# A change to a kernel

A Trainium2 kernel in raw Bass. Each change is traced through the code before it is run; then its result is given, and at the end why.

## The inputs

From the reference program:

~~~python
kernel_name = 'mk_macaron_d1_jaxref_r8_ad4abf'
_drawn_inputs = setup_inputs
def setup_inputs(seed: int=0):
    np.random.seed(seed)
    _w = jnp.asarray
    def _L0_attn_setup():
        import jax, jax.numpy as jnp
        import numpy as np
        B, N, D = (4, 512, 128)
        EPS = 1e-05
        key = jax.random.key(seed)
        kx, kq, kk, kv, ka, kg, ko = jax.random.split(key, 7)
        s = D ** (-0.5)
        return {'x': jax.random.normal(kx, (B, N, D), dtype=jnp.float32), 'gamma': jnp.ones((D,), dtype=jnp.float32), 'wq': jax.random.normal(kq, (D, D), dtype=jnp.float32) * s, 'wk': jax.random.normal(kk, (D, D), dtype=jnp.float32) * s, 'wv': jax.random.normal(kv, (D, D), dtype=jnp.float32) * s, 'wa': jax.random.normal(ka, (D, 2 * D), dtype=jnp.float32) * s, 'wg': jax.random.normal(kg, (D, D), dtype=jnp.float32) * s, 'wo': jax.random.normal(ko, (D, D), dtype=jnp.float32) * s}
    _L0_attn_in = _L0_attn_setup()
    def _L0_ffn_setup():
        import jax, jax.numpy as jnp
        import numpy as np
        B, S, D, E, H = (2, 128, 128, 16, 256)
        TOP_K = 2
        TEMP = 1.0
        key = jax.random.key(seed)
        ks = jax.random.split(key, 4)
        sc_d = 1.0 / np.sqrt(D)
        sc_h = 1.0 / np.sqrt(H)
        return {'x': jax.random.normal(ks[0], (B, S, D), dtype=jnp.float32), 'Wr': jax.random.normal(ks[1], (D, E), dtype=jnp.float32) * sc_d, 'br': jnp.zeros((E,), dtype=jnp.float32), 'W1': jax.random.normal(ks[2], (E, D, H), dtype=jnp.float32) * sc_d, 'b1': jnp.zeros((E, H), dtype=jnp.float32), 'W2': jax.random.normal(ks[3], (E, H, D), dtype=jnp.float32) * sc_h, 'b2': jnp.zeros((E, D), dtype=jnp.float32)}
    _L0_ffn_in = _L0_ffn_setup()
    _d = {'L0_attn_x': _L0_attn_in['x'], 'L0_attn_gamma': _L0_attn_in['gamma'], 'L0_attn_wq': _L0_attn_in['wq'], 'L0_attn_wk': _L0_attn_in['wk'], 'L0_attn_wv': _L0_attn_in['wv'], 'L0_attn_wa': _L0_attn_in['wa'], 'L0_attn_wg': _L0_attn_in['wg'], 'L0_attn_wo': _L0_attn_in['wo'], 'L0_ffn_Wr': _L0_ffn_in['Wr'], 'L0_ffn_br': _L0_ffn_in['br'], 'L0_ffn_W1': _L0_ffn_in['W1'], 'L0_ffn_b1': _L0_ffn_in['b1'], 'L0_ffn_W2': _L0_ffn_in['W2'], 'L0_ffn_b2': _L0_ffn_in['b2']}
    _x0 = _d['L0_attn_x']
    _d['L0_attn_x'] = jax.random.normal(jax.random.fold_in(jax.random.key(seed), 1), (32, 256, 128), dtype=_x0.dtype)
    del _x0
    return _d
def setup_inputs(seed=0):
    import zlib
    import numpy as np
    out = dict(_drawn_inputs(seed))
    spreads = {'L0_attn_gamma': (1.0, 0.2),
     'L0_ffn_br': (0.0, 0.1),
     'L0_ffn_b1': (0.0, 0.1),
     'L0_ffn_b2': (0.0, 0.1)}
    factors = {}
    for name, (base, spread) in spreads.items():
        noise = np.random.default_rng([zlib.crc32(name.encode()), seed]).standard_normal(out[name].shape)
        drawn = base * np.exp(spread * noise) if base else spread * noise
        out[name] = jnp.asarray(drawn.astype(out[name].dtype))
    for name, factor in factors.items():
        out[name] = (out[name] * factor).astype(out[name].dtype)
    return out
~~~

## The kernel

This version passes the check below. Parts that the changes do not touch are left out, as marked.

~~~python
import concourse.bass as bass
from concourse import mybir
from contextlib import ExitStack
P = 128
D = 128
B, N = 32, 256
E, H = 16, 256
G = 4
T = B * N // G // P
C = N // T
BG = B // G
NT = 2 * T + E
NP = NT // 2
SLOTS = 4
XBUF = 3
EPS = 1e-5
TINY = 1e-18
ORDER = [("N", (0, 0), None), ("R", 0, 0), ("K", 0, 0), ("N", (0, 1), None), ("R", 0, 1), ("K", 0, 1), ("E", 0, 0),
         ("N", (0, 2), None), ("R", 0, 2), ("G", 0, 0), ("K", 0, 2), ("E", 0, 1), ("C", 0, 0),
         ("N", (0, 3), 0), ("R", 0, 3), ("T", 0), ("G", 0, 1), ("K", 0, 3), ("A", 0), ("C", 0, 1), ("A1", 0), ("E", 0, 2),
         ("A2", 0), ("A3", 0),
         ("N", (1, 0), 1), ("R", 1, 0), ("T", 1), ("G", 0, 2), ("K", 1, 0), ("A", 1), ("C", 0, 2), ("A1", 1), ("E", 0, 3),
         ("A2", 1), ("A3", 1),
         ("N", (1, 1), 2), ("R", 1, 1), ("T", 2), ("G", 0, 3), ("K", 1, 1), ("A", 2), ("C", 0, 3), ("A1", 2), ("E", 1, 0),
         ("A2", 2), ("A3", 2),
         ("N", (1, 2), 3), ("R", 1, 2), ("T", 3), ("G", 1, 0), ("K", 1, 2), ("A", 3), ("C", 1, 0), ("A1", 3), ("E", 1, 1),
         ("A2", 3), ("A3", 3),
         ("N", (1, 3), None), ("R", 1, 3), ("G", 1, 1), ("K", 1, 3), ("E", 1, 2), ("C", 1, 1), ("E", 1, 3),
         ("G", 1, 2), ("C", 1, 2), ("G", 1, 3), ("C", 1, 3)]
def build(nc, x, gamma, wq, wk, wv, wa, wg, wo, wr, br, w1, b1, w2, b2, out):
    f32, bf16, i32, u32 = mybir.dt.float32, mybir.dt.bfloat16, mybir.dt.int32, mybir.dt.uint32
    ALU = mybir.AluOpType
    ACT = mybir.ActivationFunctionType
    AX = mybir.AxisListType
    ds = bass.ds
    add, sub, mult = ALU.add, ALU.subtract, ALU.mult
    x_v = x.rearrange("(g b) (c l) d -> g (b c) l d", g=G, l=T)
    out_v = out.rearrange("(g b) (c l) d -> g (b c) l d", g=G, l=T)
    rows_in = [nc.dram_tensor(f"rows_in{g}", (NT * P, D), f32, kind="Internal").ap() for g in range(G)]
    rows_out = [nc.dram_tensor(f"rows_out{g}", (NT * P, D), f32, kind="Internal").ap() for g in range(G)]
    up_weights = nc.dram_tensor("up_weights", (E, D, H + 2), f32, kind="Internal").ap()
    bias2_parts = nc.dram_tensor("bias2_parts", (3, E, D), bf16, kind="Internal").ap()
    kind_no = {}
    psum_before = {}
    seen, last = {}, None
    for st in ORDER:
        kind_no[st] = seen.get(st[0], 0)
        seen[st[0]] = kind_no[st] + 1
        psum_before[st] = last
        if st[0] in ("R", "A", "E", "A3"):
            last = st
    with ExitStack() as ctx:
        def sb(name, shape, dt):
            return ctx.enter_context(nc.sbuf_tensor(name, shape, dt))
        def sem(name):
            return ctx.enter_context(nc.semaphore(name))
        X = sb("X", [P, G, T, D], f32)
        XL = sb("XL", [P, XBUF, T, D], f32)
        WUP = sb("WUP", [P, SLOTS, 2, H + 2], f32)
        W2 = sb("W2", [P, E * H], f32)
        B2R = sb("B2R", [3, E * D], bf16)
        WA = sb("WA", [P, 6, D], f32)
        WO = sb("WO", [P, D], f32)
        WR = sb("WR", [P, E], f32)
        BR = sb("BR", [P, E], f32)
        GM = sb("GM", [P, 1], f32)
        GS = sb("GS", [P, 1], f32)
        ident = sb("ident", [P, P], f32)
        onesf = sb("onesf", [P, P], f32)
        before = sb("before", [P, P], bf16)
# ... lines 71 to 74 left out
        IDX = sb("IDX", [P, G, T, 2], u32)
        WGT = sb("WGT", [P, G, 2, T], f32)
# ... lines 77 to 79 left out
        m2 = sb("m2", [P, 2 * T], f32)
# ... lines 81 to 83 left out
        rs = sb("rs", [P, 2 * T], f32)
        na = sb("na", [P, 2 * T], f32)
        nb = sb("nb", [P, 2 * T], f32)
        XT = sb("XT", [P, T * D], f32)
        LG = sb("LG", [P, T, E], f32)
        MX = sb("MX", [P, T, 8], f32)
        IX = sb("IX", [P, T, 8], u32)
        IXF = sb("IXF", [P, T, 2], f32)
# ... lines 92 to 112 left out
        qg = sb("qg", [P, T * P], f32)
        S = sb("S", [P, T, 4, P], f32)
        scratch = sb("scratch", [P, 1024], f32)
        S_flat = S[:].rearrange("p l f c -> p (l f c)")
        W = T * P
        tmp = [S_flat[:, i * W:(i + 1) * W] for i in range(4)]
        XN = kv[:].rearrange("p (l d) -> p l d", l=T)
        Y = XT[:, 0:4 * P].rearrange("p (f b c) -> p f b c", f=4, b=BG)
        zeros = kv[:]
        b2f = S_flat[0:E, 0:D]
        b2p = S_flat[0:E, 1024:2048].bitcast(bf16)[:, 0:3 * D].rearrange("e (k h) -> e k h", k=3)
        hot = scratch[:, 0:512].rearrange("p (k t e) -> p k t e", k=2, t=T)
        sel = scratch[:, 512:1024].rearrange("p (k t e) -> p k t e", k=2, t=T)
        tcmp = scratch[0:1, 0:NT * E].rearrange("p (t e) -> p t e", t=NT)
        t1 = scratch[:, 0:512].rearrange("p (f c) -> p f c", f=4)
        t2 = scratch[:, 512:1024].rearrange("p (f c) -> p f c", f=4)
        ps = [ctx.enter_context(nc.psum_tensor(f"bank{i}", [P, 512], f32)) for i in range(8)]
        x_in = [sem(f"x_in{g}") for g in range(G)]
        zeroed = [sem(f"zeroed{g}") for g in range(G)]
        w_in, down_in, up_put = sem("w_in"), sem("down_in"), sem("up_put")
        bias_in, parts_out, bias_rows = sem("bias_in"), sem("parts_out"), sem("bias_rows")
        consts, zero_ready, parts_ready = sem("consts"), sem("zero_ready"), sem("parts_ready")
        dve_chain, pool_chain = sem("dve_chain"), sem("pool_chain")
        rank_read, x_added, gs_ready = sem("rank_read"), sem("x_added"), sem("gs_ready")
        xl_ready, xt_ps, xt_sb, logits_ps = sem("xl_ready"), sem("xt_ps"), sem("xt_sb"), sem("logits_ps")
        gap_ready, gap_exp, mask_ready, rank_ps, rows_ready = (sem("gap_ready"), sem("gap_exp"), sem("mask_ready"),
                                                             sem("rank_ps"), sem("rows_ready"))
        scattered = [sem(f"scattered{i}") for i in range(XBUF)]
        logits_read = sem("logits_read")
        xs_in = [sem(f"xs_in{i}") for i in range(2)]
        eo_out = [sem(f"eo_out{i}") for i in range(2)]
        up_in = [sem(f"up_in{i}") for i in range(SLOTS)]
        xsT_ps, xsT_sb, hid_ps, hid_sb = sem("xsT_ps"), sem("xsT_sb"), sem("hid_ps"), sem("hid_sb")
        eo_ps, eo_sb = sem("eo_ps"), sem("eo_sb")
        got_in = [sem(f"got_in{i}") for i in range(4)]
        combined = sem("combined")
        xn_ready, xnT_ps, xnT_sb = sem("xn_ready"), sem("xnT_ps"), sem("xnT_sb")
        proj_ps, proj_act, proj_dve = sem("proj_ps"), sem("proj_act"), sem("proj_dve")
        r2_ready, r_ready, log_ready, inv_ready = sem("r2_ready"), sem("r_ready"), sem("log_ready"), sem("inv_ready")
        m_ready, sg_ready = sem("m_ready"), sem("sg_ready")
        y_ready, wo_ps, stored = sem("y_ready"), sem("wo_ps"), sem("stored")
        block = ctx.enter_context(nc.Block())
        small_weights, down_weights, up_parts = 9 * 16, 2 * 16, 3 * 16
        @block.sync
        def _(sp):
            sp.dma_start(X[:, 0, :, :], x_v[0]).then_inc(x_in[0], 16)
            sp.dma_start(b2f, b2).then_inc(bias_in, 16)
            sp.dma_start(WR[:], wr).then_inc(w_in, 16)
            sp.dma_start(BR[:], br.partition_broadcast(P)).then_inc(w_in, 16)
            sp.dma_start(GM[:], gamma.rearrange("(d o) -> d o", o=1)).then_inc(w_in, 16)
# ... lines 163 to 167 left out
            for c in range(2):
                sp.dma_start(up_weights[:, :, H + c:H + c + 1],
                             b1[:, c * P:(c + 1) * P].rearrange("e (p o) -> e p o", o=1),
                             allow_slow_non_contiguous=True).then_inc(up_put, 16)
            sp.dma_start(X[:, 1, :, :], x_v[1]).then_inc(x_in[1], 16)
            sp.wait_ge(zero_ready, 1)
# ... lines 174 to 188 left out
            def experts(n, f, g):
                rn = kind_no[("R", f, g)]
                def load_rows(d, old=True):
                    if old:
                        sp.wait_ge(xsT_ps, n * NP - 2 + d * 2)
                def load_weights(d, v, old=True):
                    words = sp.value_load(TE4[0:1, g, ds(d, 1)], min_val=0, max_val=E ** 4 - 1)
                    for h in range(2):
                        u = 2 * v + h
                        if old:
                            sp.wait_ge(hid_sb, n * NP + (h - 3) + d * 2)
                        for a in range(2):
                            e = (words // E ** (2 * h + a)) % E if 2 * h + a < 3 else words // E ** 3
                            sp.dma_start(WUP[:, u, a, :],
                                         up_weights[ds(e, 1), :, :].rearrange("o d h -> (o d) h")).then_inc(up_in[u], 16)
                def rows(d, v):
                    sp.dma_start(xs[:, v, :, :],
                                 rows_in[g][ds(d * 4 * P, 4 * P), :].rearrange("(q p) d -> p q d", p=P)).then_inc(xs_in[v], 16)
                sp.wait_ge(rows_ready, rn + 1)
                load_weights(0, 0, n > 0)
                sp.wait_ge(scattered[rn % XBUF], 16 * 2 * T * (rn // XBUF + 1))
                for d in range(2):
                    load_rows(d, n > 0)
                    rows(d, d)
                load_weights(1, 1, n > 0)
                with sp.Fori(1, NP // SLOTS) as q:
                    for v in range(2):
                        load_rows(q * 2 + v)
                        rows(q * 2 + v, v)
                        load_weights(q * 2 + v, v)
# ... lines 219 to 235 left out
        def _(pool):
            chain = [0]
            def link(ins):
                chain[0] += 1
                ins.then_inc(pool_chain, 1)
                pool.wait_ge(pool_chain, chain[0])
            pool.memset(zeros, 0.0).then_inc(zero_ready, 1)
            pool.memset(ones[:], 1.0)
            link(pool.memset(onesf[:], 1.0))
            pool.affine_select(out=ident[:], in_=onesf[:], compare_op=ALU.is_equal, fill=0.0, base=0,
                               pattern=[[-1, P]], channel_multiplier=1)
            pool.affine_select(out=before[:], in_=onesf[:], compare_op=ALU.is_gt, fill=0.0, base=0,
                               pattern=[[1, P]], channel_multiplier=-1)
            link(pool.iota(iota_i[:], [[1, NT]], base=0, channel_multiplier=0))
            link(pool.memset(keep[:], 1.0))
            pool.memset(keep[:, :, 0:1], 0.0)
            pool.tensor_copy(iota_f[:], iota_i[:]).then_inc(consts, 1)
            def scatter(n, f, g):
                pool.wait_ge(rows_ready, n + 1)
                pool.wait_ge(zeroed[g], 16 * (NT // T))
                for j in range(T):
                    for k in range(2):
                        pool.indirect_dma_start(rows_in[g], bass.IndirectOffsetOnAxis(IDX[:, g, j, k:k + 1], 0),
                                                XL[:, n % XBUF, j, :], None).then_inc(scattered[n % XBUF], 16)
            def gather(n, en, f, g):
                for u in range(2):
                    pool.wait_ge(eo_out[u], 16 * (NP // SLOTS) * (en + 1))
                if n > 0:
                    pool.wait_ge(combined, n * 4)
                for j in range(T):
                    for k in range(2):
                        pool.indirect_dma_start(got[:, j, k, :], None, rows_out[g],
                                                bass.IndirectOffsetOnAxis(IDX[:, g, j, k:k + 1], 0)).then_inc(got_in[j // 4], 16)
            for st in ORDER:
                if st[0] == "K":
                    scatter(kind_no[st], st[1], st[2])
                if st[0] == "G":
                    gather(kind_no[st], kind_no[("E",) + st[1:]], st[1], st[2])
        @block.scalar
        def _(act):
            def route(n):
                for i in range(4):
                    act.wait_ge(xt_ps, 4 * n + i + 1)
                    act.activation(XT[:, i * 512:(i + 1) * 512], ps[i][:], ACT.Copy).then_inc(xt_sb, 1)
            def weigh(n):
                act.wait_ge(gap_ready, n + 1)
                act.activation(gexp[:], gap[:], ACT.Exp).then_inc(gap_exp, 1)
            def experts(n, g):
                at = n * NP
                def gelu(m, v, u):
                    act.wait_ge(hid_ps, at + m + 1)
                    for k in range(4):
                        ins = act.activation(hidT[:, v, k * P:(k + 1) * P], ps[2 + v][:, k * P:(k + 1) * P], ACT.Gelu,
                                             bias=WUP[:, u, k // 2, H + k % 2:H + k % 2 + 1])
                    ins.then_inc(hid_sb, 1)
                def move_eo(m, u, q=None):
                    act.wait_ge(eo_ps, at + m + 1)
                    if q is not None and u % 2 == 0:
                        act.wait_ge(eo_out[u // 2], 16 * (n * (NP // SLOTS) + q))
                    act.activation(eo[:, u // 2, u % 2 * 2:u % 2 * 2 + 2, :].rearrange("p a b -> p (a b)"),
                                   ps[6 + u % 2][:, 0:256], ACT.Copy).then_inc(eo_sb, 1)
                def store(m, u):
                    act.wait_ge(eo_sb, at + m + 2)
                    act.dma_start(rows_out[g][ds(m * 2 * P, 4 * P), :].rearrange("(q p) d -> p q d", p=P),
                                  eo[:, u // 2, :, :]).then_inc(eo_out[u // 2], 16)
                def move_xsT(m, v):
                    act.wait_ge(xsT_ps, at + m + 1)
                    act.activation(xsT[:, v, :], ps[v][:, 0:256], ACT.Copy).then_inc(xsT_sb, 1)
                def step(m, u, q, static):
                    if not static or m < NP:
                        gelu(m, u % 2, u)
                    if u % 2 == 1 and (not static or m >= 3):
                        store(m - 3, (u - 3) % SLOTS)
                    if not static or m + 2 < NP:
                        move_xsT(m + 2, u % 2)
                    if not static or m >= 1:
                        late = q + (u - 1) // SLOTS
                        move_eo(m - 1, (u - 1) % SLOTS, late if not static or late + n > 0 else None)
                move_xsT(0, 0)
                move_xsT(1, 1)
                for m in range(2 * SLOTS):
                    step(m, m % SLOTS, m // SLOTS, True)
                with act.Fori(2, NP // SLOTS - 1) as q:
                    for u in range(SLOTS):
                        step(q * SLOTS + u, u, q, False)
                for m in range(NP - SLOTS, NP + 1):
                    step(m, m % SLOTS, m // SLOTS, True)
                store(NP - 2, (NP - 2) % SLOTS)
            def turn(n, routed):
                act.wait_ge(logits_ps, routed)
                for i in range(4):
                    act.wait_ge(xnT_ps, 4 * n + i + 1)
                    act.activation(XT[:, i * 512:(i + 1) * 512], ps[i][:], ACT.Copy, scale=GS[:, 0:1]).then_inc(xnT_sb, 1)
            def product(n, k):
                act.wait_ge(proj_ps, 24 * n + k + 1)
                return ps[(6 + k) % 8][:]
            def attention(n):
                for blk in range(4):
                    cols = slice(blk * 512, (blk + 1) * 512)
                    steps = slice(blk * 4, blk * 4 + 4)
                    act.activation(kv[:, cols], product(n, 4 * blk), ACT.Copy).then_inc(proj_act, 1)
                    for w, part in ((2, cr), (3, ci)):
                        got_product = product(n, 4 * blk + w)
                        act.activation(part[:, steps, :].rearrange("p a b -> p (a b)"), got_product, ACT.Copy)
                        act.activation(tmp[w - 2][:, cols], got_product, ACT.Square).then_inc(proj_act, 1)
                act.wait_ge(r2_ready, n + 1)
                act.activation(tmp[2], tmp[0], ACT.Sqrt).then_inc(r_ready, 1)
            def gate(n):
                act.wait_ge(r_ready, n + 1)
                act.activation(tmp[0], tmp[2], ACT.Ln).then_inc(log_ready, 1)
                act.wait_ge(log_ready, n + 1)
                act.activation(tmp[0], tmp[0], ACT.Exp, scale=-1.0).then_inc(inv_ready, 1)
                act.activation(tmp[1], tmp[2], ACT.Sigmoid).then_inc(m_ready, 1)
                for blk in range(4):
                    cols = slice(blk * 512, (blk + 1) * 512)
                    act.activation(qg[:, cols], product(n, 16 + 2 * blk), ACT.Copy).then_inc(proj_act, 1)
                    act.activation(tmp[3][:, cols], product(n, 17 + 2 * blk), ACT.Copy).then_inc(proj_act, 1)
                act.wait_ge(proj_act, 20 * (n + 1))
                act.activation(tmp[3], tmp[3], ACT.Silu).then_inc(sg_ready, 1)
            act.wait_ge(w_in, small_weights)
            act.activation(GS[:], GM[:], ACT.Copy, scale=float(D) ** 0.5).then_inc(gs_ready, 1)
            act.wait_ge(gs_ready, 1)
            routed = 0
            for st in ORDER:
                if st[0] == "R":
                    route(kind_no[st])
                    routed += 1
                if st[0] == "K":
                    weigh(kind_no[st])
                if st[0] == "E":
                    experts(kind_no[st], st[2])
                if st[0] == "T":
                    turn(kind_no[st], routed)
                if st[0] == "A":
                    attention(kind_no[st])
                if st[0] == "A1":
                    gate(kind_no[st])
        @block.tensor
        def _(pe):
            def free_banks(st):
                old = psum_before[st]
                if old is None:
                    return
                done = kind_no[old] + 1
                if old[0] == "R":
                    pe.wait_ge(rank_read, done)
                if old[0] == "E":
                    pe.wait_ge(eo_sb, NP * done)
                if old[0] == "A":
                    pe.wait_ge(proj_act, 20 * done)
                    pe.wait_ge(proj_dve, 4 * done)
                if old[0] == "A3":
                    pe.wait_ge(x_added, 4 * done)
            def route(st, n):
                free_banks(st)
                if n == 0:
                    pe.wait_ge(consts, 1)
                for i in range(4):
                    pe.wait_ge(xl_ready, 4 * n + i + 1)
                    for j in range(4):
                        ins = pe.transpose(ps[i][:, j * P:(j + 1) * P], XL[:, n % XBUF, 4 * i + j, :], ident[:])
                    ins.then_inc(xt_ps, 1)
                if n == 0:
                    pe.wait_ge(w_in, small_weights)
                for j in range(T):
                    if j % 4 == 0:
                        pe.wait_ge(xt_sb, 4 * n + j // 4 + 1)
                    ins = pe.matmul(ps[4][:, j * E:(j + 1) * E], XT[:, j * P:(j + 1) * P], WR[:], start=True, stop=True)
                ins.then_inc(logits_ps, 1)
            def rank(n):
                pe.wait_ge(mask_ready, n + 1)
                flat = mask[:].rearrange("p t e -> p (t e)")
                pe.matmul(ps[5][:, 0:T * E], before[:], flat, start=True, stop=True)
                pe.matmul(ps[5][:, T * E:2 * T * E], ones[:], flat, start=True, stop=True).then_inc(rank_ps, 1)
            def experts(st, n, f, g):
                at = n * NP
                free_banks(st)
                pe.wait_ge(rows_ready, kind_no[("R", f, g)] + 1)
                if n == 0:
                    pe.wait_ge(bias_rows, 16)
                    pe.wait_ge(down_in, down_weights)
                def turn_x(m, u, q):
                    if u % 2 == 0:
                        pe.wait_ge(xs_in[u // 2], 16 * (n * (NP // SLOTS) + q + 1))
                    for a in range(2):
                        ins = pe.transpose(ps[u % 2][:, a * P:(a + 1) * P], xs[:, u // 2, u % 2 * 2 + a, :], ident[:])
                    ins.then_inc(xsT_ps, 1)
                def up(m, u, q):
                    pe.wait_ge(up_in[u], 32 * (n * (NP // SLOTS) + q + 1))
                    pe.wait_ge(xsT_sb, at + m + 1)
                    for a in range(2):
                        for c in range(2):
                            k = 2 * a + c
                            ins = pe.matmul(ps[2 + u % 2][:, k * P:(k + 1) * P], WUP[:, u, a, c * P:(c + 1) * P],
                                            xsT[:, u % 2, a * P:(a + 1) * P], start=True, stop=True)
                    ins.then_inc(hid_ps, 1)
                def experts_of(m):
                    both = pe.value_load(TE2[0:1, g, ds(m, 1)], min_val=0, max_val=E * E - 1)
                    return both % E, both // E
                def down(m, v, pair, old):
                    pe.wait_ge(hid_sb, at + m + 1)
                    if old:
# ... lines 438 to 445 left out
                def step(m, u, q, static):
                    if not static or m < NP:
                        up(m, u, q)
                    if not static or m >= 1:
                        pair = experts_of(m - 1)
                    if not static or m + 2 < NP:
                        turn_x(m + 2, (u + 2) % SLOTS, q + (u + 2) // SLOTS)
                    if not static or m >= 1:
                        down(m - 1, (u - 1) % 2, pair, not static or m >= 3)
                turn_x(0, 0, 0)
                turn_x(1, 1, 0)
                for m in range(SLOTS):
                    step(m, m, 0, True)
                with pe.Fori(1, NP // SLOTS - 1) as q:
                    for u in range(SLOTS):
                        step(q * SLOTS + u, u, q, False)
                for m in range(NP - SLOTS, NP + 1):
                    step(m, m % SLOTS, m // SLOTS, True)
            def turn(n):
                for i in range(4):
                    pe.wait_ge(xn_ready, 4 * n + i + 1)
                    for j in range(4):
                        ins = pe.transpose(ps[i][:, j * P:(j + 1) * P], XN[:, 4 * i + j, :], ident[:])
                    ins.then_inc(xnT_ps, 1)
            def attention(n, routed):
                products = [(w, blk) for blk in range(4) for w in (2, 3, 4, 5)] + [(w, blk) for blk in range(4) for w in (0, 1)]
                for k, (w, blk) in enumerate(products):
                    if k == 0:
                        pe.wait_ge(logits_read, routed)
                    if k < 6:
                        pe.wait_ge(xnT_sb, 4 * n + max(blk + 1, k - 1))
                    if blk > 1 and w == 2:
                        pe.wait_ge(xnT_sb, 4 * n + blk + 1)
                    if k == 7:
                        pe.wait_ge(rank_read, routed)
                    if k >= 8:
                        old, old_blk = products[k - 8]
                        if old == 3:
                            pe.wait_ge(proj_dve, 4 * n + old_blk + 1)
                        else:
                            pe.wait_ge(proj_act, 20 * n + 3 * old_blk + {2: 1, 4: 2, 5: 3}[old])
                    pe.matmul(ps[(6 + k) % 8][:], WA[:, w, :], XT[:, blk * 512:(blk + 1) * 512],
                              start=True, stop=True).then_inc(proj_ps, 1)
            def project(st, n, g):
                free_banks(st)
                pe.wait_ge(y_ready, n + 1)
                for i in range(4):
                    for j in range(4):
                        ins = pe.matmul(ps[i][:, j * D:(j + 1) * D], kv[:, (4 * i + j) * P:(4 * i + j + 1) * P], WO[:],
                                        start=True, stop=True)
                    ins.then_inc(wo_ps, 1)
            routed = 0
            for st in ORDER:
                if st[0] == "R":
                    route(st, kind_no[st])
                    routed += 1
                if st[0] == "K":
                    rank(kind_no[st])
                if st[0] == "E":
                    experts(st, kind_no[st], st[1], st[2])
                if st[0] == "T":
                    turn(kind_no[st])
                if st[0] == "A":
                    attention(kind_no[st], routed)
                if st[0] == "A3":
                    project(st, kind_no[st], st[1])
        @block.vector
        def _(dve):
            chain = [0]
            def link(ins, times=1):
                chain[0] += times
                ins.then_inc(dve_chain, 1)
                dve.wait_ge(dve_chain, chain[0])
            def norm(n, router, ga):
                if router is not None and router[0] == 0:
                    dve.wait_ge(x_in[router[1]], 16)
                if ga == 0:
                    for i in range(G):
# ... lines 524 to 544 left out
                link(dve.tensor_tensor(var[:, c], var[:, c], df[:, c], add))
                dve.tensor_scalar(vh[:, c], var[:, c], -0.5, None, mult)
                link(dve.tensor_scalar(rs[:, c].bitcast(i32), var[:, c].bitcast(i32), -0.5, float(0x5f3759df), mult, add))
                for _ in range(3):
                    link(dve.tensor_tensor(na[:, c], rs[:, c], rs[:, c], mult))
                    link(dve.tensor_tensor(na[:, c], na[:, c], vh[:, c], mult))
                    link(dve.scalar_tensor_tensor(out=rs[:, c], in0=na[:, c], scalar=1.5, in1=rs[:, c], op0=add, op1=mult))
                link(dve.scalar_tensor_tensor(out=nb[:, c], in0=m2[:, c], scalar=-0.5, in1=rs[:, c], op0=mult, op1=mult))
                if router is not None:
                    rn = kind_no[("R",) + router]
                    if rn >= XBUF:
                        dve.wait_ge(scattered[rn % XBUF], 16 * 2 * T * (rn // XBUF))
                    normalize(router[1], XL[:, rn % XBUF, :, :], 0, xl_ready)
                if ga is not None:
                    normalize(ga, XN, T, xn_ready)
            def normalize(g, out, col, ready):
                for j in range(T):
                    ins = dve.tensor_scalar(out[:, j, :], X[:, g, j, :], rs[:, col + j:col + j + 1], nb[:, col + j:col + j + 1],
                                            mult, add)
                    if j % 4 == 3:
                        ins.then_inc(ready, 1)
            def route(n, f, g):
                xl = XL[:, n % XBUF, :, :]
                dve.wait_ge(xl_ready, (T // 4) * (n + 1))
                xg = X[:, g, :, :].rearrange("p t d -> p (t d)")
                dve.scalar_tensor_tensor(out=xg, in0=xl.rearrange("p t d -> p (t d)"), scalar=0.5, in1=xg, op0=mult, op1=add)
                dve.wait_ge(logits_ps, n + 1)
                dve.tensor_tensor(LG[:], ps[4][:, 0:T * E].rearrange("p (t e) -> p t e", t=T),
                                  BR[:].unsqueeze(1).broadcast_to([P, T, E]), add).then_inc(logits_read, 1)
                dve.wait_ge(logits_read, n + 1)
                for j in range(T):
                    ins = dve.max(MX[:, j, :], LG[:, j, :])
                link(ins)
                dve.tensor_tensor(gap[:], MX[:, :, 1], MX[:, :, 0], sub).then_inc(gap_ready, 1)
                for j in range(T):
                    ins = dve.max_index(IX[:, j, :], MX[:, j, :], LG[:, j, :])
                link(ins)
                link(dve.tensor_copy(IXF[:], IX[:, :, 0:2]))
                for k in range(2):
                    ins = dve.tensor_tensor(hot[:, k, :, :], iota_f[:, 0:E].unsqueeze(1).broadcast_to([P, T, E]),
                                            IXF[:, :, k:k + 1].broadcast_to([P, T, E]), ALU.is_equal)
                link(ins)
                dve.tensor_tensor(mask[:], hot[:, 0, :, :], hot[:, 1, :, :], add).then_inc(mask_ready, 1)
            def rank(n, f, g):
                link(dve.memset(cnt[:, :, 0:1], 0.0))
                dve.wait_ge(rank_ps, n + 1)
                link(dve.tensor_copy(cnt[:, :, 1:T + 1], ps[5][:, T * E:2 * T * E].rearrange("p (t e) -> p e t", t=T)))
                link(dve.tensor_tensor_scan(off[:].rearrange("p e t -> p (e t)"), keep[:].rearrange("p e t -> p (e t)"),
                                            cnt[:].rearrange("p e t -> p (e t)"), 0.0, mult, add))
                link(dve.tensor_scalar(nte[:], off[:, :, T:T + 1].rearrange("p e o -> p (e o)"), 1.0 / P, 127.0 / 256.0, mult, add))
                link(dve.tensor_scalar(nte[:], nte[:], 12582912.0, -12582912.0, add, add))
                link(dve.tensor_tensor_scan(cum[:], onesf[:, 0:E], nte[:], 0.0, mult, add))
                link(dve.tensor_tensor(basee[:], cum[:], nte[:], sub))
                link(dve.scalar_tensor_tensor(out=off[:, :, 0:T], in0=basee[:].unsqueeze(2).broadcast_to([P, E, T]),
                                              scalar=float(P), in1=off[:, :, 0:T], op0=mult, op1=add))
                ins = dve.tensor_tensor(pos[:], ps[5][:, 0:T * E].rearrange("p (t e) -> p t e", t=T),
                                        off[:, :, 0:T].rearrange("p e t -> p t e"), add)
                ins.then_inc(rank_read, 1)
                dve.wait_ge(rank_read, n + 1)
                for k in range(2):
                    ins = dve.tensor_tensor(sel[:, k, :, :], hot[:, k, :, :], pos[:], mult)
                link(ins)
                for k in range(2):
                    ins = dve.tensor_reduce(rowf[:, :, k:k + 1], sel[:, k, :, :], AX.X, add)
                link(ins)
                dve.tensor_copy(IDX[:, g, :, :], rowf[:])
                link(dve.tensor_tensor(tcmp, iota_f[0:1, :].unsqueeze(2).broadcast_to([1, NT, E]),
                                       cum[0:1, :].unsqueeze(1).broadcast_to([1, NT, E]), ALU.is_ge))
                link(dve.tensor_reduce(tef[:].unsqueeze(2), tcmp, AX.X, add))
                link(dve.tensor_scalar(tef[:], tef[:], float(E - 1), None, ALU.min))
                tef2, tep2 = tef[:].rearrange("o (i a) -> o i a", a=2), tep[:].rearrange("o (i a) -> o i a", a=2)
                link(dve.scalar_tensor_tensor(out=tep[:], in0=tef2[:, :, 1], scalar=float(E), in1=tef2[:, :, 0],
                                              op0=mult, op1=add))
                dve.tensor_copy(TE2[0:1, g, :], tep[:])
                dve.scalar_tensor_tensor(out=TE4[0:1, g, :], in0=tep2[:, :, 1], scalar=float(E * E), in1=tep2[:, :, 0],
                                         op0=mult, op1=add).then_inc(rows_ready, 1)
                dve.wait_ge(gap_exp, n + 1)
                link(dve.tensor_scalar(den[:], gexp[:], 1.0, None, add))
                link(dve.reciprocal(den[:], den[:]))
                link(dve.tensor_scalar(WGT[:, g, 0, :], den[:], 0.5, None, mult))
                link(dve.tensor_tensor(WGT[:, g, 1, :], WGT[:, g, 0, :], gexp[:], mult))
            def combine(n, g):
# ... lines 627 to 635 left out
                dve.wait_ge(combined, 4 * (n + 1))
            def attention(n, g):
                for blk in range(4):
                    cols = slice(blk * 512, (blk + 1) * 512)
                    k = 4 * blk + 1
                    dve.wait_ge(proj_act, 20 * n + 3 * blk + 1)
                    dve.wait_ge(proj_ps, 24 * n + k + 1)
                    dve.tensor_tensor(kv[:, cols], ps[(6 + k) % 8][:], kv[:, cols], mult).then_inc(proj_dve, 1)
                dve.wait_ge(proj_act, 20 * n + 12)
                dve.scalar_tensor_tensor(out=tmp[0], in0=tmp[0], scalar=TINY * TINY, in1=tmp[1],
                                         op0=add, op1=add).then_inc(r2_ready, 1)
            def gate(n):
                crf, cif = cr[:].rearrange("p l c -> p (l c)"), ci[:].rearrange("p l c -> p (l c)")
                dve.wait_ge(inv_ready, n + 1)
                dve.wait_ge(proj_ps, 24 * (n + 1))
                link(dve.tensor_tensor(XT[:], tmp[2], tmp[0], mult))
                link(dve.scalar_tensor_tensor(out=tmp[0], in0=XT[:], scalar=2.0, in1=tmp[0], op0=sub, op1=mult))
                dve.wait_ge(m_ready, n + 1)
                link(dve.scalar_tensor_tensor(out=tmp[0], in0=tmp[0], scalar=-1.0, in1=tmp[1], op0=mult, op1=mult))
                dve.scalar_tensor_tensor(out=crf, in0=crf, scalar=TINY, in1=tmp[0], op0=add, op1=mult)
                dve.tensor_tensor(cif, cif, tmp[0], mult)
                dve.wait_ge(sg_ready, n + 1)
                link(dve.tensor_tensor(qg[:], qg[:], tmp[3], mult))
            def scan(n):
                dve.tensor_copy(S[:, 0, 0, :], kv[:, 0:P])
                dve.memset(S[:, 0, 1, :], 0.0)
                dve.tensor_copy(S[:, 0, 2, :], cr[:, 0, :])
                link(dve.tensor_copy(S[:, 0, 3, :], ci[:, 0, :]))
                for l in range(1, T):
                    old, new = S[:, l - 1, :, :], S[:, l, :, :].rearrange("p (a r) c -> p a r c", a=2)
                    dve.tensor_tensor(t1, cr[:, l:l + 1, :].broadcast_to([P, 4, P]), old, mult)
                    link(dve.tensor_tensor(t2, ci[:, l:l + 1, :].broadcast_to([P, 4, P]), old, mult))
                    dve.tensor_tensor(new[:, :, 0, :], t1[:, 0:4:2, :], t2[:, 1:4:2, :], sub).then_inc(dve_chain, 1)
                    chain[0] += 1
                    dve.tensor_tensor(new[:, :, 1, :], t1[:, 1:4:2, :], t2[:, 0:4:2, :], add)
                    dve.wait_ge(dve_chain, chain[0])
                    link(dve.tensor_tensor(S[:, l, 0, :], S[:, l, 0, :], kv[:, l * P:(l + 1) * P], add))
                link(dve.tensor_copy(Y[:], S[:, T - 1, :, :].rearrange("p f (b c) -> p f b c", b=BG)))
                d = 1
                while d < C:
                    m = C - d
                    rows = 4 if 2 * d < C else 2
                    p1, p2 = (t[:, 0:rows, 0:BG * m].rearrange("p f (b c) -> p f b c", b=BG) for t in (t1, t2))
                    for p, f in ((p1, 2), (p2, 3)):
                        ins = dve.tensor_tensor(p, Y[:, f:f + 1, :, d:C].broadcast_to([P, rows, BG, m]),
                                                Y[:, 0:rows, :, 0:m], mult)
                    link(ins)
                    for f in range(0, rows, 2):
                        dve.tensor_tensor(p1[:, f, :, :], p1[:, f, :, :], p2[:, f + 1, :, :], sub)
                        ins = dve.tensor_tensor(p1[:, f + 1, :, :], p1[:, f + 1, :, :], p2[:, f, :, :], add)
                    link(ins)
                    ins = dve.tensor_tensor(Y[:, 0:2, :, d:C], Y[:, 0:2, :, d:C], p1[:, 0:2, :, :], add)
                    if rows == 4:
                        ins = dve.tensor_copy(Y[:, 2:4, :, d:C], p1[:, 2:4, :, :])
                    link(ins)
                    d *= 2
                h, ar, ai = (S[:, :, f, :].rearrange("p l (b c) -> p l b c", b=BG)[:, :, :, 1:C] for f in (0, 2, 3))
                kr, ki = (Y[:, f:f + 1, :, 0:C - 1].broadcast_to([P, T, BG, C - 1]) for f in (0, 1))
                dve.tensor_tensor(ar, ar, kr, mult)
                link(dve.tensor_tensor(ai, ai, ki, mult))
                link(dve.tensor_tensor(h, h, ar, add))
                link(dve.tensor_tensor(h, h, ai, sub))
                dve.tensor_tensor(kv[:].rearrange("p (l c) -> p l c", l=T), S[:, :, 0, :],
                                  qg[:].rearrange("p (l c) -> p l c", l=T), mult).then_inc(y_ready, 1)
            def add_attention(n, g):
                for i in range(4):
                    dve.wait_ge(wo_ps, 4 * n + i + 1)
                    xq = X[:, g, 4 * i:4 * i + 4, :].rearrange("p t d -> p (t d)")
                    dve.tensor_tensor(xq, ps[i][:], xq, add).then_inc(x_added, 1)
                dve.wait_ge(x_added, 4 * (n + 1))
            dve.wait_ge(bias_in, 16)
# ... lines 707 to 729 left out
_INS = ["L0_attn_x", "L0_attn_gamma", "L0_attn_wq", "L0_attn_wk", "L0_attn_wv", "L0_attn_wa", "L0_attn_wg", "L0_attn_wo",
        "L0_ffn_Wr", "L0_ffn_br", "L0_ffn_W1", "L0_ffn_b1", "L0_ffn_W2", "L0_ffn_b2"]
def kernel(**inputs):
# ... lines 733 to 737 left out
    for name in _INS:
        a = np.ascontiguousarray(inputs[name])
        arrays["in_" + name] = a
        args.append(nc.dram_tensor("in_" + name, a.shape, mybir.dt.from_np(a.dtype), kind="ExternalInput").ap())
    args.append(nc.dram_tensor("out_0", (B, N, D), mybir.dt.float32, kind="ExternalOutput").ap())
# ... lines 743 to 745 left out
~~~

## The check

Each version is built for the chip and then run in the instruction-level simulator with its race detector on. The run must end, and the outputs must be finite and agree with the reference within bounds. A version can fail by a data race, a semaphore race, a deadlock, NaN or inf, wrong values, a read of memory that it has not written, or a refusal by the build. The simulator fills memory that was never written with NaN and refuses most reads of bytes that still belong to an earlier tile. The race detector takes semaphore waits and drains, with what follows from them, as order. Queue order serves between TensorE's matmuls and transposes, except in the row-tile case below; on another engine it does not order a compute instruction's write after an earlier compute instruction's read, whatever the distance. It also counts as data races, when nothing orders them, two engines on one PSUM bank and 32-partition quadrant, reads included; two matmuls from different row tiles of one tiling mode into one bank and quadrant; and two Pool instructions in which different Q7 cores both read or both write the same 16 partitions, the cores being counted from each operand's start partition. A wait on an engine's compute instruction covers its earlier compute instructions. Most reads of SBUF or PSUM bytes last written under another tensor's name are refused, padding included.

## Change 1, to the kernel above

~~~diff
--- before.py
+++ after.py
@@ -15,16 +15,17 @@
 XBUF = 3
 EPS = 1e-5
 TINY = 1e-18
-ORDER = [("N", (0, 0), None), ("R", 0, 0), ("K", 0, 0), ("N", (0, 1), None), ("R", 0, 1), ("K", 0, 1), ("E", 0, 0),
-         ("N", (0, 2), None), ("R", 0, 2), ("G", 0, 0), ("K", 0, 2), ("E", 0, 1), ("C", 0, 0),
-         ("N", (0, 3), 0), ("R", 0, 3), ("T", 0), ("G", 0, 1), ("K", 0, 3), ("A", 0), ("C", 0, 1), ("A1", 0), ("E", 0, 2),
+ORDER = [("N", (0, 0), None), ("R", 0, 0), ("K", 0, 0), ("N", (0, 1), None), ("R", 0, 1), ("K", 0, 1),
+         ("N", (0, 2), None), ("N", (0, 3), None), ("E", 0, 0), ("R", 0, 2), ("G", 0, 0), ("K", 0, 2), ("R", 0, 3),
+         ("E", 0, 1), ("C", 0, 0),
+         ("N", None, 0), ("T", 0), ("A0", 0), ("G", 0, 1), ("K", 0, 3), ("A", 0), ("C", 0, 1), ("A1", 0), ("E", 0, 2),
          ("A2", 0), ("A3", 0),
-         ("N", (1, 0), 1), ("R", 1, 0), ("T", 1), ("G", 0, 2), ("K", 1, 0), ("A", 1), ("C", 0, 2), ("A1", 1), ("E", 0, 3),
-         ("A2", 1), ("A3", 1),
-         ("N", (1, 1), 2), ("R", 1, 1), ("T", 2), ("G", 0, 3), ("K", 1, 1), ("A", 2), ("C", 0, 3), ("A1", 2), ("E", 1, 0),
-         ("A2", 2), ("A3", 2),
-         ("N", (1, 2), 3), ("R", 1, 2), ("T", 3), ("G", 1, 0), ("K", 1, 2), ("A", 3), ("C", 1, 0), ("A1", 3), ("E", 1, 1),
-         ("A2", 3), ("A3", 3),
+         ("N", (1, 0), 1), ("R", 1, 0), ("T", 1), ("A0", 1), ("G", 0, 2), ("K", 1, 0), ("A", 1), ("C", 0, 2), ("A1", 1),
+         ("E", 0, 3), ("A2", 1), ("A3", 1),
+         ("N", (1, 1), 2), ("R", 1, 1), ("T", 2), ("A0", 2), ("G", 0, 3), ("K", 1, 1), ("A", 2), ("C", 0, 3), ("A1", 2),
+         ("E", 1, 0), ("A2", 2), ("A3", 2),
+         ("N", (1, 2), 3), ("R", 1, 2), ("T", 3), ("A0", 3), ("G", 1, 0), ("K", 1, 2), ("A", 3), ("C", 1, 0), ("A1", 3),
+         ("E", 1, 1), ("A2", 3), ("A3", 3),
          ("N", (1, 3), None), ("R", 1, 3), ("G", 1, 1), ("K", 1, 3), ("E", 1, 2), ("C", 1, 1), ("E", 1, 3),
          ("G", 1, 2), ("C", 1, 2), ("G", 1, 3), ("C", 1, 3)]
 def build(nc, x, gamma, wq, wk, wv, wa, wg, wo, wr, br, w1, b1, w2, b2, out):
@@ -47,7 +48,7 @@
         kind_no[st] = seen.get(st[0], 0)
         seen[st[0]] = kind_no[st] + 1
         psum_before[st] = last
-        if st[0] in ("R", "A", "E", "A3"):
+        if st[0] in ("R", "T", "A", "E", "A3"):
             last = st
     with ExitStack() as ctx:
         def sb(name, shape, dt):
@@ -126,6 +127,10 @@
         tcmp = scratch[0:1, 0:NT * E].rearrange("p (t e) -> p t e", t=NT)
         t1 = scratch[:, 0:512].rearrange("p (f c) -> p f c", f=4)
         t2 = scratch[:, 512:1024].rearrange("p (f c) -> p f c", f=4)
+        def carried(f):
+            return S[:, :, f, :].rearrange("p l (b c) -> p l b c", b=BG)[:, :, :, 1:C]
+        def carried_in(f):
+            return Y[:, f:f + 1, :, 0:C - 1].broadcast_to([P, T, BG, C - 1])
         ps = [ctx.enter_context(nc.psum_tensor(f"bank{i}", [P, 512], f32)) for i in range(8)]
         x_in = [sem(f"x_in{g}") for g in range(G)]
         zeroed = [sem(f"zeroed{g}") for g in range(G)]
@@ -139,6 +144,8 @@
                                                              sem("rank_ps"), sem("rows_ready"))
         scattered = [sem(f"scattered{i}") for i in range(XBUF)]
         logits_read = sem("logits_read")
+        norm_ready, xn_ready_act = sem("norm_ready"), sem("xn_ready_act")
+        k_ready, fixed, qg_ready = sem("k_ready"), sem("fixed"), sem("qg_ready")
         xs_in = [sem(f"xs_in{i}") for i in range(2)]
         eo_out = [sem(f"eo_out{i}") for i in range(2)]
         up_in = [sem(f"up_in{i}") for i in range(SLOTS)]
@@ -266,13 +273,31 @@
                     for k in range(2):
                         pool.indirect_dma_start(got[:, j, k, :], None, rows_out[g],
                                                 bass.IndirectOffsetOnAxis(IDX[:, g, j, k:k + 1], 0)).then_inc(got_in[j // 4], 16)
+            def gate(n):
+                pool.wait_ge(sg_ready, n + 1)
+                pool.tensor_tensor(qg[:], qg[:], tmp[3], mult).then_inc(qg_ready, 1)
+            def carry(n):
+                pool.wait_ge(k_ready, n + 1)
+                ai, ki = carried(3), carried_in(1)
+                pool.tensor_tensor(ai, ai, ki, mult).then_inc(fixed, 1)
             for st in ORDER:
+                if st[0] == "A1":
+                    gate(kind_no[st])
+                if st[0] == "A2":
+                    carry(kind_no[st])
                 if st[0] == "K":
                     scatter(kind_no[st], st[1], st[2])
                 if st[0] == "G":
                     gather(kind_no[st], kind_no[("E",) + st[1:]], st[1], st[2])
         @block.scalar
         def _(act):
+            def normalize(n, g):
+                act.wait_ge(norm_ready, n + 1)
+                for j in range(T // 2, T):
+                    ins = act.activation(XN[:, j, :], X[:, g, j, :], ACT.Identity,
+                                         scale=rs[:, T + j:T + j + 1], bias=nb[:, T + j:T + j + 1])
+                    if j % 4 == 3:
+                        ins.then_inc(xn_ready_act, 1)
             def route(n):
                 for i in range(4):
                     act.wait_ge(xt_ps, 4 * n + i + 1)
@@ -357,6 +382,8 @@
             act.wait_ge(gs_ready, 1)
             routed = 0
             for st in ORDER:
+                if st[0] == "N" and st[2] is not None:
+                    normalize(kind_no[st], st[2])
                 if st[0] == "R":
                     route(kind_no[st])
                     routed += 1
@@ -377,7 +404,7 @@
                 if old is None:
                     return
                 done = kind_no[old] + 1
-                if old[0] == "R":
+                if old[0] == "R" and st[0] == "R":
                     pe.wait_ge(rank_read, done)
                 if old[0] == "E":
                     pe.wait_ge(eo_sb, NP * done)
@@ -390,17 +417,18 @@
                 free_banks(st)
                 if n == 0:
                     pe.wait_ge(consts, 1)
-                for i in range(4):
-                    pe.wait_ge(xl_ready, 4 * n + i + 1)
-                    for j in range(4):
-                        ins = pe.transpose(ps[i][:, j * P:(j + 1) * P], XL[:, n % XBUF, 4 * i + j, :], ident[:])
-                    ins.then_inc(xt_ps, 1)
                 if n == 0:
                     pe.wait_ge(w_in, small_weights)
-                for j in range(T):
-                    if j % 4 == 0:
-                        pe.wait_ge(xt_sb, 4 * n + j // 4 + 1)
-                    ins = pe.matmul(ps[4][:, j * E:(j + 1) * E], XT[:, j * P:(j + 1) * P], WR[:], start=True, stop=True)
+                for i in range(5):
+                    if i < 4:
+                        pe.wait_ge(xl_ready, 4 * n + i + 1)
+                        for j in range(4):
+                            ins = pe.transpose(ps[i][:, j * P:(j + 1) * P], XL[:, n % XBUF, 4 * i + j, :], ident[:])
+                        ins.then_inc(xt_ps, 1)
+                    if i > 0:
+                        pe.wait_ge(xt_sb, 4 * n + i)
+                        for j in range(4 * i - 4, 4 * i):
+                            ins = pe.matmul(ps[4][:, j * E:(j + 1) * E], XT[:, j * P:(j + 1) * P], WR[:], start=True, stop=True)
                 ins.then_inc(logits_ps, 1)
             def rank(n):
                 pe.wait_ge(mask_ready, n + 1)
@@ -461,16 +489,21 @@
                         step(q * SLOTS + u, u, q, False)
                 for m in range(NP - SLOTS, NP + 1):
                     step(m, m % SLOTS, m // SLOTS, True)
-            def turn(n):
+            def turn(st, n):
+                free_banks(st)
                 for i in range(4):
-                    pe.wait_ge(xn_ready, 4 * n + i + 1)
+                    if i < 2:
+                        pe.wait_ge(xn_ready, 2 * n + i + 1)
+                    else:
+                        pe.wait_ge(xn_ready_act, 2 * n + i - 1)
                     for j in range(4):
                         ins = pe.transpose(ps[i][:, j * P:(j + 1) * P], XN[:, 4 * i + j, :], ident[:])
                     ins.then_inc(xnT_ps, 1)
-            def attention(n, routed):
+            def attention(n, routed, some):
                 products = [(w, blk) for blk in range(4) for w in (2, 3, 4, 5)] + [(w, blk) for blk in range(4) for w in (0, 1)]
-                for k, (w, blk) in enumerate(products):
-                    if k == 0:
+                for k in some:
+                    w, blk = products[k]
+                    if k == 6:
                         pe.wait_ge(logits_read, routed)
                     if k < 6:
                         pe.wait_ge(xnT_sb, 4 * n + max(blk + 1, k - 1))
@@ -504,9 +537,11 @@
                 if st[0] == "E":
                     experts(st, kind_no[st], st[1], st[2])
                 if st[0] == "T":
-                    turn(kind_no[st])
+                    turn(st, kind_no[st])
+                if st[0] == "A0":
+                    attention(kind_no[st], routed, range(4))
                 if st[0] == "A":
-                    attention(kind_no[st], routed)
+                    attention(kind_no[st], routed, range(4, 24))
                 if st[0] == "A3":
                     project(st, kind_no[st], st[1])
         @block.vector
@@ -549,16 +584,18 @@
                     link(dve.tensor_tensor(na[:, c], rs[:, c], rs[:, c], mult))
                     link(dve.tensor_tensor(na[:, c], na[:, c], vh[:, c], mult))
                     link(dve.scalar_tensor_tensor(out=rs[:, c], in0=na[:, c], scalar=1.5, in1=rs[:, c], op0=add, op1=mult))
-                link(dve.scalar_tensor_tensor(out=nb[:, c], in0=m2[:, c], scalar=-0.5, in1=rs[:, c], op0=mult, op1=mult))
+                dve.scalar_tensor_tensor(out=nb[:, c], in0=m2[:, c], scalar=-0.5, in1=rs[:, c],
+                                         op0=mult, op1=mult).then_inc(norm_ready, 1)
+                dve.wait_ge(norm_ready, n + 1)
                 if router is not None:
                     rn = kind_no[("R",) + router]
                     if rn >= XBUF:
                         dve.wait_ge(scattered[rn % XBUF], 16 * 2 * T * (rn // XBUF))
-                    normalize(router[1], XL[:, rn % XBUF, :, :], 0, xl_ready)
+                    normalize(router[1], XL[:, rn % XBUF, :, :], 0, T, xl_ready)
                 if ga is not None:
-                    normalize(ga, XN, T, xn_ready)
-            def normalize(g, out, col, ready):
-                for j in range(T):
+                    normalize(ga, XN, T, T // 2, xn_ready)
+            def normalize(g, out, col, tiles, ready):
+                for j in range(tiles):
                     ins = dve.tensor_scalar(out[:, j, :], X[:, g, j, :], rs[:, col + j:col + j + 1], nb[:, col + j:col + j + 1],
                                             mult, add)
                     if j % 4 == 3:
@@ -653,15 +690,15 @@
                 dve.wait_ge(m_ready, n + 1)
                 link(dve.scalar_tensor_tensor(out=tmp[0], in0=tmp[0], scalar=-1.0, in1=tmp[1], op0=mult, op1=mult))
                 dve.scalar_tensor_tensor(out=crf, in0=crf, scalar=TINY, in1=tmp[0], op0=add, op1=mult)
-                dve.tensor_tensor(cif, cif, tmp[0], mult)
-                dve.wait_ge(sg_ready, n + 1)
-                link(dve.tensor_tensor(qg[:], qg[:], tmp[3], mult))
+                link(dve.tensor_tensor(cif, cif, tmp[0], mult))
             def scan(n):
                 dve.tensor_copy(S[:, 0, 0, :], kv[:, 0:P])
                 dve.memset(S[:, 0, 1, :], 0.0)
                 dve.tensor_copy(S[:, 0, 2, :], cr[:, 0, :])
                 link(dve.tensor_copy(S[:, 0, 3, :], ci[:, 0, :]))
                 for l in range(1, T):
+                    if l == 3 * T // 4:
+                        dve.wait_ge(qg_ready, n + 1)
                     old, new = S[:, l - 1, :, :], S[:, l, :, :].rearrange("p (a r) c -> p a r c", a=2)
                     dve.tensor_tensor(t1, cr[:, l:l + 1, :].broadcast_to([P, 4, P]), old, mult)
                     link(dve.tensor_tensor(t2, ci[:, l:l + 1, :].broadcast_to([P, 4, P]), old, mult))
@@ -687,13 +724,15 @@
                     ins = dve.tensor_tensor(Y[:, 0:2, :, d:C], Y[:, 0:2, :, d:C], p1[:, 0:2, :, :], add)
                     if rows == 4:
                         ins = dve.tensor_copy(Y[:, 2:4, :, d:C], p1[:, 2:4, :, :])
-                    link(ins)
+                    if 2 * d < C:
+                        link(ins)
                     d *= 2
-                h, ar, ai = (S[:, :, f, :].rearrange("p l (b c) -> p l b c", b=BG)[:, :, :, 1:C] for f in (0, 2, 3))
-                kr, ki = (Y[:, f:f + 1, :, 0:C - 1].broadcast_to([P, T, BG, C - 1]) for f in (0, 1))
-                dve.tensor_tensor(ar, ar, kr, mult)
-                link(dve.tensor_tensor(ai, ai, ki, mult))
+                ins.then_inc(k_ready, 1)
+                dve.wait_ge(k_ready, n + 1)
+                h, ar, ai = (carried(f) for f in (0, 2, 3))
+                link(dve.tensor_tensor(ar, ar, carried_in(0), mult))
                 link(dve.tensor_tensor(h, h, ar, add))
+                dve.wait_ge(fixed, n + 1)
                 link(dve.tensor_tensor(h, h, ai, sub))
                 dve.tensor_tensor(kv[:].rearrange("p (l c) -> p l c", l=T), S[:, :, 0, :],
                                   qg[:].rearrange("p (l c) -> p l c", l=T), mult).then_inc(y_ready, 1)
~~~

### Trace

1. Hunks in order.
- ORDER: N(0,2) and N(0,3) precede E(0,0), R(0,3) precedes E(0,1), and `("N", None, 0)` and `A0` stages are added.
- `T` joins the psum_before kinds.
- Views `carried` (S) and `carried_in` (Y, inside XT), and five semaphores.
- Pool: `gate` on qg/tmp[3] and `carry` on S field 3.
- ACT: half of XN.
- PE: free_banks skips rank_read unless R follows R; route is interleaved; turn gets free_banks; attention is split at k=4; the logits_read wait moves to k=6.
- DVE: norm_ready replaces a link; XN is halved; the qg product and the ai product leave; k_ready, qg_ready and fixed waits come in.

2. Sizes: T=16, C=16, BG=8, W=2048, NP=24. No SBUF tensor is added, so there is no space growth.

3. Does early N(0,3) overwrite live XL? rn=3 takes slot 0. DVE waits `scattered[0]` for 16\*2\*16\*1=512, the increments of K(0,0), which Pool issues before any gather. PE's transposes of slot 0 ended before logits_ps 1, which DVE awaited, and later DVE chain waits cover its own read. Slot 1 at rn=4 waits for 512 on scattered[1], and slot 0 at rn=6 waits for 1024. E(0,0) needs only rows_ready 1, set by K(0,0), so the early wait blocks nothing it depends on.

4. Could the two early norms confuse xl_ready? N(0,2) brings it to 12 and N(0,3) to 16. route(2) needs 9..12 and route(3) needs 13..16, all from DVE in program order. The rs and nb columns are rewritten in N(0,3) after `link(...var...)`, whose wait covers N(0,2)'s normalize reads. That closes it.

5. R(0,3) now lies far from K(0,3), with C(0,0) and N(None,0) between. `mask`, `gap` and the logits have no printed writer there. `hot` lies in scratch. combine and the statistics part of norm are partly left out, so whether they use scratch is not printed. PE keeps bank 5 for rank; the printed expert users touch banks 0,1 (xsT), 2,3 (hid) and 6,7 (eo), not 4 or 5.

6. Is the narrowed rank_read wait enough?
- E(0,0) follows R(0,1): banks 0-3 were read by ACT, and route at i=4 waits xt_sb 4n+4. Banks 4 and 5 are not used by E.
- R(0,2) follows E(0,0): eo_sb 24 covers ACT's reads. Bank 4's reader for route 1 finished before mask_ready 2, which PE's rank(1) awaited.
- Bank 5 in rank(2) waits mask_ready 3, which DVE raises only after its rank_read wait.
- R(0,3) follows R(0,2): rank_read 3, from K(0,2), earlier in ORDER.
- E(0,1) follows R(0,3). Banks 6,7 from E(0,0) were freed by R(0,2)'s wait. Closed.

7. Route interleave: i=0 transposes into bank 0; i=1 fills bank 1, waits xt_sb 4n+1, then multiplies tiles 0..3; i=4 multiplies tiles 12..15, so `ins` is the last matmul for logits_ps. ACT needs only xt_ps, so there is no cycle. XT block 0's earlier PE reads completed before the new xt_ps, as matmuls complete in program order.

8. T(0) follows E(0,1), and free_banks waits eo_sb 48. T(1) follows R(1,0), whose xt_sb waits have emptied banks 0-3. A0 takes k=0..3, banks 6,7,0,1. k=2 waits xnT_sb 4n+1 and k=3 waits 4n+2, so banks 0 and 1 were read. Banks 6,7 were freed by E's eo_sb wait, in T(0) or in A3's free_banks. Banks 4 and 5 are reached at k=6,7, with logits_read and rank_read at `routed`=4 for n=0. K(0,3) comes before A on PE and DVE, so both values arrive. k=23 reuses the bank of k=15 and waits proj_act for the old product.

9. XN halves. DVE writes tiles 0..7, two xn_ready increments; ACT writes tiles 8..15, two xn_ready_act increments. PE for n=0 waits 1,2 and 1,2; for n=3 it waits 7,8 and 7,8. ACT's wait is norm_ready at the N number; the call passing n in DVE is left out, though the signature has it. For ga 0 the kv zero source was safe before DVE's XN write; the lines under `if ga == 0` come before norm_ready, so ACT inherits their waits.

10. Does ACT read stable data? nb carries norm_ready, rs was linked before, and X group 0 was finished by C(0,0) with its `combined` wait. The next rewrite of rs columns T.. is in N(1,0), after DVE waited for proj_act from ACT instructions behind normalize. X[:, g] is rewritten by A3, after that proj_act wait too. Previous PE reads of kv ended at wo_ps, which DVE awaited. Identity with [P,1] fp32 scale and bias is an affine form; the Trainium skill gives pointer scale and bias as legal.

11. Pool gate: sg_ready follows Silu, behind ACT's qg copies. Operands are SBUF fp32. tmp[3] is S_flat columns 6144..8191, which is l=12..15. scan first writes l=12 at the trip where `l == 3 * T // 4`, that is 12, behind the qg_ready wait. Trip 1 writes l=1 in old tmp[0]; trip 11 writes old tmp[2], whose ACT Sigmoid read ended by m_ready. DVE's crf and cif writes are covered by the new link.

12. Scan ladder: d=1,2,4 link; d=8 has rows=2, `ins` is the Y[:, 0:2] add, and `2 * d < C` is false. That instruction raises k_ready instead, and DVE waits n+1. Pool then reads Y row 1 and updates S field 3, columns 1..15, shape [128,16,8,15]. DVE meanwhile touches fields 2 and 0 and reads Y row 0. The bytes are disjoint. `h - ai` comes after fixed n+1. y reads qg behind qg_ready, waited at l=12.

13. Pool operands start at partition 0, so each core keeps its own 16 partitions, and neither instruction touches PSUM.

14. Deadlock search: Pool goes G(0,1), K(0,3), gate(0), carry(0), G(0,2), K(1,0). gate needs ACT A1, which needs DVE A and PE A; C(0,1) needs G(0,1), already issued. carry needs DVE scan, which needs gate. PE E(0,2) needs rows scattered by K(0,2), earlier. ACT's N(1,0) wait needs DVE A3, which needs PE project after E(0,2), whose ACT part is earlier. No cycle.

15. Weighing: nothing printed fails. The riskiest new access is DVE's scan into tmp[3] while Pool reads it, closed by `dve.wait_ge(qg_ready, n + 1)` at l=12. The residual risk is scratch across C(0,0) and N(None,0). The forecast is a pass.

Verdict before the run: it passes the check (chance of passing: 86 in 100).

### Result

The version passed the check.

## Why change 1 passed

A near version deadlocked:

~~~text
DeadlockException: Deadlock detected!
simulate(): machine quiescent with 29 timeline(s) still parked — deadlock:
  core 0 I-13754: parked on SemWait { wait: SyncWait { sync_type: semaphore, id: 129, ant_name: Some("rank_ps"), wait_mode: sem_ge_imm, wait_value: Some(4), wait_reg: None }, receive_overhead_ns: 7 }
  core 0 I-15688: parked on SemWait { wait: SyncWait { sync_type: semaphore, id: 148, ant_name: Some("xsT_ps"), wait_mode: sem_ge_reg, wait_value: None, wait_reg: Some("SP_tmp_409") }, receive_overhead_ns: 0 }
[cut]
~~~

From that version to this one:

~~~diff
--- before.py
+++ after.py
@@ -49,5 +49,5 @@
         seen[st[0]] = kind_no[st] + 1
         psum_before[st] = last
-        if st[0] in ("R", "A", "E", "A3"):
+        if st[0] in ("R", "T", "A", "E", "A3"):
             last = st
     with ExitStack() as ctx:
@@ -405,5 +405,5 @@
                     return
                 done = kind_no[old] + 1
-                if old[0] == "R":
+                if old[0] == "R" and st[0] == "R":
                     pe.wait_ge(rank_read, done)
                 if old[0] == "E":
@@ -490,5 +490,6 @@
                 for m in range(NP - SLOTS, NP + 1):
                     step(m, m % SLOTS, m // SLOTS, True)
-            def turn(n):
+            def turn(st, n):
+                free_banks(st)
                 for i in range(4):
                     if i < 2:
@@ -537,5 +538,5 @@
                     experts(st, kind_no[st], st[1], st[2])
                 if st[0] == "T":
-                    turn(kind_no[st])
+                    turn(st, kind_no[st])
                 if st[0] == "A0":
                     attention(kind_no[st], routed, range(4))
~~~

The easiest break is E(0,1) in the new ORDER. It follows R(0,3) on TensorE, while K(0,3) comes only after T(0) and A0. In the near version `if old[0] == "R":` makes E(0,1) wait for `rank_read` 4. The Vector engine raises that in its `rank(3)`, behind `dve.wait_ge(rank_ps, n + 1)`, which is `rank_ps` 4. TensorE raises `rank_ps` 4 in K(0,3), queued behind E(0,1). The message shows I-13754 parked on exactly `rank_ps` 4. I-15688, parked on `xsT_ps`, is likely SP loading rows for E(0,1), whose transposes never start.

`if old[0] == "R" and st[0] == "R":` removes that wait. The banks stay safe without it. The experts use banks 0 to 3, 6 and 7, and `rank` uses bank 5. Route's loop at i=4 waits `xt_sb` 4n+4, so ScalarE has emptied banks 0 to 3. R(0,3) still waits `rank_read` 3, which K(0,2), earlier in ORDER, supplies. Attention reaches banks 4 and 5 only at k=6 and k=7, behind `logits_read` and `rank_read`, after K(0,3).

The deciding rule comes from the code: a queue cannot wait for a count whose producer depends on that queue's own later instruction.

On a chip. No chip run of this version is shown, and a pass in the simulator leaves that open.

The trace in hindsight. The forecast was right. Step 6 decided it by showing that the experts need neither bank 4 nor bank 5, so the narrowed wait leaves no conflict. It never noted that the unnarrowed wait would have closed a cycle at E(0,1), and step 14 did not test that stage either.

Step 3 is false in "E(0,0) needs only rows_ready 1": TensorE also waits `bias_rows` 16 and `down_in` 32, and SP waits `scattered[0]` 512. Its conclusion about the early norms stands.

Step 5 left `scratch` use in left-out lines open, and step 9 rested on the unprinted norm calls. The pass settles both for the checker.

To carry over. When a stage order is changed so that several stages fall between a producer's first part and its second, recompute each "previous user" wait and check that its count does not depend on a later instruction of the same queue. Before such a wait is narrowed, list the banks each stage really touches.
